# A change to a kernel

A Trainium2 kernel in raw Bass. Each change is traced through the code before it is run; then its result is given, and at the end why.

## The inputs

From the reference program:

~~~python
kernel_name = 'mk_hybrid_d1_jaxref_r8_20dd0f'
~~~

The reference program's inputs, by name, type and shape:

~~~text
L0_attn_a_x: float32 [16, 256, 128]
L0_attn_a_Wq: float32 [128, 128]
L0_attn_a_bq: float32 [128]
L0_attn_a_Wk: float32 [128, 128]
L0_attn_a_bk: float32 [128]
L0_attn_a_Wv: float32 [128, 128]
L0_attn_a_bv: float32 [128]
L0_attn_a_Wo: float32 [128, 128]
L0_attn_a_bo: float32 [128]
L0_attn_b_c_attn_w: float32 [128, 384]
L0_attn_b_c_attn_b: float32 [384]
L0_attn_b_c_proj_w: float32 [128, 128]
L0_attn_b_c_proj_b: float32 [128]
L0_ffn_gate_w: float32 [64, 128]
L0_ffn_gate_bias: float32 [64]
L0_ffn_Wg: float32 [64, 88, 128]
L0_ffn_Wu: float32 [64, 88, 128]
L0_ffn_Wd: float32 [64, 128, 88]
L0_ffn_Sg: float32 [176, 128]
L0_ffn_Su: float32 [176, 128]
L0_ffn_Sd: float32 [128, 176]
~~~

## The kernel

This version passes the check below. Parts that the changes do not touch are left out, as marked.

~~~python
from contextlib import ExitStack
import numpy as np
import concourse.bass as bass
from concourse import mybir
F32 = mybir.dt.float32
F32R = mybir.dt.float32r
F16 = mybir.dt.float16
BF16 = mybir.dt.bfloat16
I32 = mybir.dt.int32
ACT = mybir.ActivationFunctionType
ALU = mybir.AluOpType
AX = mybir.AxisListType
P = 128
D = 128
BATCH, SEQ = 16, 256
TOKENS = BATCH * SEQ
TILE = 512
NTILES = TOKENS // TILE
NSUB = TILE // P
HEADS, HD = 16, 8
QUADS = HEADS // 4
EXPERTS, INNER = 64, 88
GROUPS, GSIZE, TOP_GROUPS = 8, 8, 4
# ... lines 24 to 28 left out
NEG = -1.0e30
SCALE = 1.0 / float(np.sqrt(HD))
NSUBS = TOKENS // P
PAIRS = NSUBS // 2
U32 = mybir.dt.uint32
RUN = 4
TAIL = 2 * P
HALF = P // 2
SLOTS = 5
LOCAL = 304
LOCAL_PAD = 320
TILE_RUNS = 32
MTILES = 368
MGROUPS = MTILES // 4
DUMP = MTILES * TILE_RUNS
RUN_ROWS = DUMP + PAIRS * P
XS, WS, HS, TS = 64.0, 16.0, 16.0, 64.0
# ... lines 46 to 51 stand in the diff
    steps = [0]
    def then(ins):
        steps[0] += 1
        ins.then_inc(made, 1)
        pool.wait_ge(made, steps[0])
# ... lines 57 to 60 left out
    for h in range(2):
        t = quadrant(g.earlier, h, h)
        then(pool.memset(t, 1.0))
        then(pool.affine_select(out=t, in_=t, compare_op=ALU.is_gt, fill=0.0, base=0, pattern=[[1, EXPERTS]],
                                channel_multiplier=-1))
        then(pool.memset(quadrant(g.same_half, h, h), 1.0))
        for k in range(2):
            t = quadrant(g.same_expert, h, k)
            then(pool.memset(t, 1.0))
            then(pool.affine_select(out=t, in_=t, compare_op=ALU.is_equal, fill=0.0, base=0,
                                    pattern=[[-1, EXPERTS]], channel_multiplier=1))
    t = quadrant(g.first_half, 0, 1)
    then(pool.memset(t, 1.0))
    then(pool.affine_select(out=t, in_=t, compare_op=ALU.is_equal, fill=0.0, base=0, pattern=[[-1, EXPERTS]],
                            channel_multiplier=1))
    then(pool.memset(g.ones16[:], 1.0))
# ... lines 77 to 84 stand in the diff
    for k in (1, 3):
        then(pool.tensor_scalar(g.local_run[:, k:k + 1], g.local_run[:, 0:1], float(P), None, ALU.add))
    then(pool.tensor_scalar(g.local_run[:, 4:5], g.local_run[:, 0:1], float(HALF), -float(HALF), ALU.is_ge, ALU.mult))
# ... lines 88 to 91 left out
def layernorm(nc, g, tag, logits, constants=False):
    with ExitStack() as ctx:
        def sb(n, s, d=F32): return ctx.enter_context(nc.sbuf_tensor(f"{tag}_{n}", s, d))
        sem = g.sems(tag)
        sq, log, rstd = (sb(n, [P, 2, TILE]) for n in ("sq", "log", "rstd"))
        xn = sb("xn", [P, 3, TILE])
        iota = sb("iota", [P, MTILES], I32) if constants else None
        centre, var = g.bank[0:3], g.bank[3:4] if logits else g.bank[3:5]
        C, V = len(centre), len(var)
        centred, squared, var_ready, log_ready, rstd_ready, normed, hi_ready, lo_ready = (
# ... lines 102 to 106 left out
        block = ctx.enter_context(nc.Block())
# ... lines 108 to 154 left out
        def _(dve):
            for n in range(NTILES + 1):
# ... lines 157 to 163 left out
                if n >= 1:
# ... lines 165 to 168 left out
                    dve.scalar_tensor_tensor(g.xl[:, at], xn[:, m % 3, :], XS, g.xh[:, at], ALU.mult, ALU.subtract).then_inc(lo_ready, 1)
        @block.gpsimd
        def _(pool):
            for m in range(NTILES):
                pool.wait_ge(normed, m + 1)
                pool.tensor_scalar(g.xh[:, m * TILE:(m + 1) * TILE], xn[:, m % 3, :], XS, None, ALU.mult).then_inc(hi_ready, 1)
            if constants:
                moe_constants(pool, g, made, iota)
def routing(nc, g, tag):
    with ExitStack() as ctx:
# ... lines 179 to 235 stand in the diff
            def link(ins):
                steps[0] += 1
                ins.then_inc(chain, 1)
                dve.wait_ge(chain, steps[0])
# ... lines 240 to 254 stand in the diff
            link(dve.tensor_tensor(small2[:], small2[:], mid[:], ALU.max))
            bq = big2[:].rearrange("p (n two) -> p n two", two=2)
            sq_ = small2[:].rearrange("p (n two) -> p n two", two=2)
            link(dve.tensor_tensor(gscore[:], bq[:, :, 0], bq[:, :, 1], ALU.max))
            link(dve.tensor_tensor(mid[:, 0:NG], bq[:, :, 0], bq[:, :, 1], ALU.min))
# ... lines 260 to 361 stand in the diff
                if k >= 4:
                    pe.wait_ge(copied, k - 3)
                out = g.bank[k % 4].bitcast(F16)
                for b in range(4):
                    at = slice((4 * k + b) * P, (4 * k + b + 1) * P)
                    pe.transpose(out[:, 2 * b * P:(2 * b + 1) * P], g.xh[:, at], g.ident16[:])
# ... lines 368 to 381 stand in the diff
            pe.matmul(ps_first, g.first_half[:], runs[:], start=True, stop=True)
            for h in range(2):
# ... lines 384 to 415 stand in the diff
        def sb(n, s, d=F32): return ctx.enter_context(nc.sbuf_tensor(f"{tag}_{n}", s, d))
        sem = g.sems(tag)
        pick = sb("pick", [P, 4, RUN, LOCAL_PAD], F16)
# ... lines 419 to 423 left out
        (offsets_ready, pick_ready, rows_ready, sent_act, sent_dve, gate_up, silu_done, h_ready, hh_ready, hl_ready,
         down_done, added, nth4_ready) = (sem(n) for n in (
# ... lines 426 to 441 left out
        block = ctx.enter_context(nc.Block())
# ... lines 443 to 572 left out
        def _(pool):
            for k in range(K):
                q, c = divmod(k, SLOTS)
                wait_sent(pool, k)
                pool.indirect_dma_start(
                    out=g.x_table, out_offset=bass.IndirectOffsetOnAxis(ap=g.row[:, q, c:c + 1].bitcast(U32), axis=0),
                    in_=sent[:, k % 6, :], in_offset=None).then_inc(written[k % 6], 16)
            for k in range(6):
                pool.wait_ge(written[k], 16 * ((K - k + 5) // 6))
def experts(nc, g, tag):
    with ExitStack() as ctx:
# ... lines 584 to 590 stand in the diff
        y = [sb(f"y{k}", [P, 4, 2, D], F16) for k in range(4)]
        ps_T, ps_gate, ps_up, ps_out = ([g.bank[2 * k], g.bank[2 * k + 1]] for k in range(4))
        (turned, xT_ready, gate_done, up_done, silu_done, h_ready, hh_ready, hl_ready, down_done, y_ready) = (
            sem(n) for n in ("turned", "xT_ready", "gate_done", "up_done", "silu_done", "h_ready", "hh_ready",
                             "hl_ready", "down_done", "y_ready"))
        yh_ready = sem("yh_ready")
        loaded = [sem(f"loaded{k}") for k in range(4)]
        stored = [sem(f"stored{k}") for k in range(4)]
        G = MGROUPS
        block = ctx.enter_context(nc.Block())
        @block.sync
        def _(sp):
            def load(s):
# ... lines 604 to 612 stand in the diff
                if s + 4 < G:
                    sp.wait_ge(turned, s + 1)
                    load(s + 4)
                if s >= 4:
                    store(s - 4)
# ... lines 618 to 624 stand in the diff
            def part(tensor, start, n):
                return tensor[:].rearrange("p e c -> p (e c)")[:, bass.ds(start, n)]
# ... lines 627 to 648 left out
            for s in range(G + 3):
                if s < G:
# ... lines 651 to 659 left out
                    m.then_inc(turned, 1)
                if s >= 3:
                    address_out(s - 3)
                if 1 <= s <= G:
                    m_ = s - 1
                    pe.wait_ge(xT_ready, m_ + 1)
                    for ps, k, free, done in ((ps_gate, 0, silu_done, gate_done), (ps_up, 2, h_ready, up_done)):
# ... lines 667 to 673 stand in the diff
                        if s < G and k == 0:
                            read(s)
                        if s < G and k == 2:
                            address_in(s, (0, 1))
                if s >= 3:
                    m_ = s - 3
                    pe.wait_ge(hh_ready, m_ + 1)
                    pe.wait_ge(hl_ready, m_ + 1)
                    if m_ >= 2:
                        pe.wait_ge(y_ready, m_ - 1)
# ... lines 684 to 694 left out
        def _(act):
            for s in range(G + 2):
                if s < G:
# ... lines 698 to 704 stand in the diff
                    act.wait_ge(gate_done, m + 1)
                    if m >= 3:
                        act.wait_ge(hl_ready, m - 2)
                    act.activation(h[m % 3][:], ps_gate[m % 2][0:INNER, :], ACT.Silu, scale=1.0 / (XS * WS)).then_inc(silu_done, 1)
                if s >= 2:
# ... lines 710 to 713 left out
                    act.activation(hh[m % 3][:], h[m % 3][:], ACT.Copy).then_inc(hh_ready, 1)
        @block.vector
        def _(dve):
            for s in range(G + 4):
                if 1 <= s <= G:
# ... lines 719 to 721 left out
                    dve.scalar_tensor_tensor(h[m % 3][:], ps_up[m % 2][0:INNER, :], HS / (XS * WS), h[m % 3][:], ALU.mult,
                                             ALU.mult).then_inc(h_ready, 1)
                if s >= 4:
# ... lines 725 to 731 stand in the diff
                    dve.scalar_tensor_tensor(y[m % 4][:, :, 1, :], out, YS / (WS * HS), y[m % 4][:, :, 0, :], ALU.mult,
                                             ALU.subtract).then_inc(y_ready, 1)
        @block.gpsimd
        def _(pool):
            for m in range(G):
                pool.wait_ge(hh_ready, m + 1)
                pool.wait_ge(h_ready, m + 1)
                if m >= 3:
                    pool.wait_ge(down_done, m - 2)
                pool.tensor_tensor(hl[m % 3][:], h[m % 3][:], hh[m % 3][:], ALU.subtract).then_inc(hl_ready, 1)
def combine(nc, g, tag, out_dram):
    with ExitStack() as ctx:
        def sb(n, s, d=F32): return ctx.enter_context(nc.sbuf_tensor(f"{tag}_{n}", s, d))
        sem = g.sems(tag)
        rows = sb("rows", [P, 3, 2, RUN, 2, D], F16)
# ... lines 747 to 749 left out
        ps_tail = g.bank[0]
        ps_block = [g.psum[:, 512:1280], g.psum[:, 1536:2304]]
        ps_out = [g.bank[5 + k][:, 0:P] for k in range(3)]
        tail_made, block_made, tail_copied, block_copied, tail_back, block_back, tail_summed, summed, added, stored = (
            sem(n) for n in ("tail_made", "block_made", "tail_copied", "block_copied", "tail_back", "block_back",
                             "tail_summed", "summed", "added", "stored"))
        tail_read = [sem(f"tail_read{k}") for k in range(2)]
        read = [sem(f"read{k}") for k in range(6)]
        block = ctx.enter_context(nc.Block())
# ... lines 759 to 868 left out
            def _(sp):
                for n in range(NTILES):
                    at = slice(n * TILE, (n + 1) * TILE)
                    sp.wait_ge(added, NSUB * (n + 1))
                    sp.dma_start(out_dram[:, at], g.x_res[:, at]).then_inc(stored, 16)
                sp.wait_ge(stored, 16 * NTILES)
def flow_attention(nc, g, ins, tag):
    with ExitStack() as ctx:
        def sb(n, s, d=F32): return ctx.enter_context(nc.sbuf_tensor(f"{tag}_{n}", s, d))
        sem = g.sems(tag)
        w16 = sb("w16", [P, 2, 3 * D], F16)
        bias, bias_hi, bias16 = sb("bias", [33, 3 * D]), sb("bias_hi", [33, 3 * D], F16), sb("bias16", [33, 3 * D], F16)
# ... lines 881 to 910 left out
        N = NTILES
# ... lines 912 to 920 left out
        ZERO_PER = 12
        block = ctx.enter_context(nc.Block())
# ... lines 923 to 1076 left out
            def link(ins):
                steps[0] += 1
                ins.then_inc(chain, 1)
                dve.wait_ge(chain, steps[0])
# ... lines 1081 to 1202 left out
        def sb(n, s, d=F32): return ctx.enter_context(nc.sbuf_tensor(f"{tag}_{n}", s, d))
        sem = g.sems(tag)
        loaded, made, hi_ready, lo_ready, bias_sum = (sem(n) for n in ("loaded", "made", "hi_ready", "lo_ready", "bias_sum"))
        stacked = [sb(n, [P, QUADS, P]) for n in ("wq", "wk")]
        wv, bv = sb("wv", [P, D]), sb("bv", [P, 1])
        block = ctx.enter_context(nc.Block())
        heads = [w[:].rearrange("p h (i r d) -> p h i r d", r=4, d=HD)[:, :, :, 0, :] for w in stacked]
        @block.sync
        def _(sp):
            pairs = [(stacked[0][:], ins["wq_b"]), (stacked[1][:], ins["wk_b"]), (wv[:], ins["wv_b"]), (g.wo_b[:], ins["wo_b"]),
                     (g.bo_b[:], ins["bo_b"]), (bv[:], ins["bv_b"].rearrange("o d -> d o"))]
            for h in range(QUADS):
                for i in range(4):
                    at = h * 32 + i * HD
                    for k, name in enumerate(("bq_b", "bk_b")):
                        pairs.append((g.bqk[at:at + HD, k:k + 1], ins[name][32 * i:32 * i + HD, h:h + 1]))
            for dst, src in pairs:
                sp.dma_start(dst, src, allow_slow_non_contiguous=True).then_inc(loaded, 16)
            sp.wait_ge(loaded, 16 * len(pairs))
        @block.gpsimd
        def _(pool):
            k = [0]
            def then(ins):
                k[0] += 1
                ins.then_inc(made, 1)
                pool.wait_ge(made, k[0])
            then(pool.tensor_copy(g.ident_b[:], g.ident[:]))
            then(pool.memset(g.mask_key[:], 0.0))
            m = g.mask_key[:].rearrange("p (c k) -> p c k", k=P)[:, 0:3:2, :]
            then(pool.affine_select(out=m, in_=m, compare_op=ALU.is_ge, fill=NEG, base=0,
                                    pattern=[[0, 2], [-1, P]], channel_multiplier=1))
        @block.scalar
        def _(act):
            act.wait_ge(loaded, 16 * 38)
            for k in range(2):
                act.activation(g.w16[:, 0, k, :].rearrange("p (h i d) -> p h i d", h=QUADS, d=HD), heads[k], ACT.Copy, scale=WS)
            act.activation(g.w16[:, 0, 2, :], wv[:], ACT.Copy, scale=WS).then_inc(hi_ready, 1)
        @block.vector
        def _(dve):
            dve.wait_ge(hi_ready, 1)
            for k in range(2):
                hi, lo = (g.w16[:, n, k, :].rearrange("p (h i d) -> p h i d", h=QUADS, d=HD) for n in range(2))
                for h in range(QUADS):
                    dve.scalar_tensor_tensor(lo[:, h], heads[k][:, h], WS, hi[:, h], ALU.mult, ALU.subtract)
            dve.scalar_tensor_tensor(g.w16[:, 1, 2, :], wv[:], WS, g.w16[:, 0, 2, :], ALU.mult, ALU.subtract)
            dve.wait_ge(bias_sum, 1)
            dve.tensor_tensor(g.bo_sum[:], g.bank[0][:, 0:1], g.bo_b[:], ALU.add).then_inc(lo_ready, 1)
        @block.tensor
        def _(pe):
            pe.wait_ge(loaded, 16 * 38)
            pe.matmul(g.bank[0][:, 0:1], g.wo_b[:], bv[:], start=True, stop=True).then_inc(bias_sum, 1)
def softmax_attention(nc, g, tag):
    with ExitStack() as ctx:
        def sb(n, s, d=F32): return ctx.enter_context(nc.sbuf_tensor(f"{tag}_{n}", s, d))
        sem = g.sems(tag)
        q_st, k_st = sb("q_st", [P, 4, QUADS, SEQ], F16), sb("k_st", [P, 4, QUADS, SEQ], F16)
        plain = sb("plain", [P, 2, TILE])
        parts = sb("parts", [P, 2, 3, TILE], F16)
# ... lines 1261 to 1278 left out
        stored = [sem(f"stored{k}") for k in range(2)]
        loaded = [sem(f"loaded{k}") for k in range(4)]
        B = BATCH
        UNITS = 4 * B
        SLOTS = UNITS + 8 + 2 + 8
        block = ctx.enter_context(nc.Block())
# ... lines 1285 to 1309 left out
        place = {use: n for n, use in enumerate(uses)}
# ... lines 1311 to 1528 left out
        def _(dve):
# ... lines 1530 to 1558 left out
            for k in range(SLOTS):
                for half in range(2):
                    if k < UNITS:
# ... lines 1562 to 1570 left out
                        if h == 3 and half == 1:
# ... lines 1572 to 1575 left out
                            rows = maxrows[:, b % 2, :, :, :].rearrange("p t h (i r) -> p t (h i) r", r=32)
# ... lines 1577 to 1580 left out
def setup(nc, g, ins, tag, first):
    with ExitStack() as ctx:
        sem = g.sems(tag)
        loaded, made, inverted = sem("loaded"), sem("made"), sem("inverted")
        iota = ctx.enter_context(nc.sbuf_tensor(f"{tag}_iota", [P, 4 * 2 * HEADS], I32))
        normal_step, loads = [], []
        gate_hi, gate_lo = sem("gate_hi"), sem("gate_lo")
        block = ctx.enter_context(nc.Block())
# ... lines 1589 to 1596 stand in the diff
            for dst, src in pairs:
                sp.dma_start(dst, src).then_inc(loaded, 16)
            sp.wait_ge(loaded, 16 * len(pairs))
            loads.append(len(pairs))
        @block.gpsimd
        def _(pool):
            k = [0]
            def then(ins):
                k[0] += 1
                ins.then_inc(made, 1)
                pool.wait_ge(made, k[0])
# ... lines 1608 to 1611 left out
            then(pool.affine_select(out=g.ident[:], in_=g.ident_f[:], compare_op=ALU.is_equal, fill=0.0, base=0,
                                    pattern=[[-1, P]], channel_multiplier=1))
# ... lines 1614 to 1621 left out
        def _(dve):
            dve.wait_ge(made, normal_step[0])
            dve.reciprocal(g.inv_normal[:], g.normal[:]).then_inc(inverted, 1)
            dve.wait_ge(gate_hi, 1)
            dve.scalar_tensor_tensor(g.gate16[:, 1, :], g.gate_wT[:], WS, g.gate16[:, 0, :], ALU.mult, ALU.subtract).then_inc(gate_lo, 1)
        @block.scalar
        def _(act):
            act.wait_ge(loaded, 16 * loads[0])
            act.activation(g.gate16[:, 0, :], g.gate_wT[:], ACT.Copy, scale=WS).then_inc(gate_hi, 1)
def build(nc, ins, outT):
    with ExitStack() as ctx:
# ... lines 1633 to 1635 left out
        def sems(tag):
            def sem(n):
                g.held.append(nc.alloc_semaphore(name=f"{tag}_{n}"))
                return g.held[-1]
            return sem
        g.sems = sems
        def sb(n, s, d=F32): return ctx.enter_context(nc.sbuf_tensor(n, s, d))
# ... lines 1643 to 1655 stand in the diff
        g.sgu, g.sd = sb("sgu", [P, SHARED_UNITS, GUW], F16), sb("sd", [INNER, SHARED_UNITS, 2 * D], F16)
        g.x_table = nc.dram_tensor("x_table", [RUN_ROWS, RUN * 2 * D], F16, kind="Internal").ap()
        g.y_table = nc.dram_tensor("y_table", [RUN_ROWS, RUN * 2 * D], F16, kind="Internal").ap()
# ... lines 1659 to 1741 left out
    arrays, ins = {}, {}
    for name, a in lay_out(inputs).items():
        arrays[f"in_{name}_dram"] = a
        ins[name] = nc.dram_tensor(f"in_{name}_dram", a.shape, mybir.dt.from_np(a.dtype), kind="ExternalInput").ap()
# ... lines 1746 to 1749 left out
~~~

## The check

Each version is built for the chip and then run in the instruction-level simulator with its race detector on. The run must end, and the outputs must be finite and agree with the reference within bounds. A version can fail by a data race, a semaphore race, a deadlock, NaN or inf, wrong values, a read of memory that it has not written, or a refusal by the build. The simulator fills memory that was never written with NaN and refuses most reads of bytes that still belong to an earlier tile.

## Change 1, to the kernel above

~~~diff
--- before.py
+++ after.py
@@ -46,6 +46,7 @@
 GUW = 4 * INNER
 YS = 16.0
 ROUND = 12582912.0
+FAR = 1024
 class Shared:
     pass
 def moe_constants(pool, g, made, iota):
@@ -77,8 +78,10 @@
     then(pool.memset(g.tri16[:], 1.0))
     then(pool.affine_select(out=g.tri16[:], in_=g.tri16[:], compare_op=ALU.is_ge, fill=0.0, base=0,
                             pattern=[[1, P]], channel_multiplier=-1))
+    then(pool.affine_select(out=g.tri16[:], in_=g.tri16[:], compare_op=ALU.not_equal, fill=float(FAR), base=0,
+                            pattern=[[1, P]], channel_multiplier=-1))
     then(pool.iota(iota[:], pattern=[[1, MTILES]], base=0, channel_multiplier=0))
-    then(pool.tensor_copy(g.ramp[:], iota[:]))
+    then(pool.tensor_scalar(g.ramp[:], iota[:], 1.0, None, ALU.mult))
     then(pool.tensor_scalar(g.minus4[:], iota[:, 0:LOCAL_PAD], -float(RUN) / EXPERTS, None, ALU.mult))
     then(pool.iota(iota[:, 0:SLOTS], pattern=[[0, SLOTS]], base=0, channel_multiplier=1))
     then(pool.tensor_copy(g.local_run[:], iota[:, 0:SLOTS]))
@@ -179,57 +182,73 @@
         def sb(n, s, d=F32): return ctx.enter_context(nc.sbuf_tensor(f"{tag}_{n}", s, d))
         sem = g.sems(tag)
         N = NSUBS * EXPERTS
+        FIRST, SECOND = slice(0, N // 2), slice(N // 2, N)
         scores = g.scores
         choice = sb("choice", [P, N])
         work = sb("work", [P, N])
-        work2 = sb("work2", [P, N])
         halves = choice[:].bitcast(F16).rearrange("p (h q m) -> p h q m", h=2, m=P)
         NG = NSUBS * GROUPS
-        big1, small1 = sb("big1", [P, NG * 4]), work2
+        big1, small1 = sb("big1", [P, NG * 4]), sb("small1", [P, NG * 4])
         big2, small2 = sb("big2", [P, NG * 2]), sb("small2", [P, NG * 2])
         mid = sb("mid", [P, NG * 2])
-        gscore, rank = sb("gscore", [P, NG]), sb("rank", [P, NG])
+        gscore, ahead, chosen = sb("gscore", [P, NG]), sb("ahead", [P, NG]), sb("chosen", [P, NG])
+        beat4, beat2, beat1 = sb("beat4", [P, NSUBS, 4, 4]), sb("beat2", [P, NSUBS * 2, 2, 2]), sb("beat1", [P, NSUBS * 4])
+        need = sb("need", [P, GROUPS])
         top8 = sb("top8", [P, NSUBS, 8])
         total = sb("total", [P, NSUBS])
         picked = sb("picked", [P, N], F16)
-        nth = big1[:].bitcast(F16)
         (runs, before, ends, start4, both, upto, base, delta, block64) = (
             sb(n, [P, PAIRS]) for n in ("runs", "before", "ends", "start4", "both", "upto", "base", "delta", "block64"))
         tiles, tile0, tile1 = sb("tiles", [P, 1]), sb("tile0", [P, 1]), sb("tile1", [P, 1])
-        parts = sb("parts", [P, PAIRS, 2], F16)
+        parts = sb("parts", [P, PAIRS, 2, 2], F16)
+        owner_end = [t[:].bitcast(F16)[:, 0:4 * LOCAL_PAD].rearrange("p (q l) -> p q l", q=4) for t in (big1, small1)]
         passed = sb("passed", [EXPERTS, MTILES], F16)
         used = sb("used", [P, PAIRS])
-        found = sb("found", [P, PAIRS, SLOTS, 2])
-        where, over = sb("where", [P, PAIRS, SLOTS]), sb("over", [P, PAIRS])
-        (scored, chain, turned, copied, picked_ready, ranked, counted, runs_ready, nth_ready, nthT_ready, placed,
-         tiles_ready, tile0_ready, halves_ready, wT_ready, wT_copied, owner_ready, parts_ready, passed_ready,
-         passed_sum, found_ready, placed_by_half) = (
-             sem(n) for n in ("scored", "chain", "turned", "copied", "picked_ready", "ranked", "counted", "runs_ready",
-                              "nth_ready", "nthT_ready", "placed", "tiles_ready", "tile0_ready", "halves_ready",
-                              "wT_ready", "wT_copied", "owner_ready", "parts_ready", "passed_ready", "passed_sum",
-                              "found_ready", "placed_by_half"))
-        ps_rank = g.psum[:, 2048:4096]
+        where, tail, over = sb("where", [P, PAIRS, 4]), sb("tail", [P, PAIRS]), sb("over", [P, PAIRS])
+        (scored, chain, turned, copied, chosen_ready, masked, picked_ready, ranked, counted, runs_ready, start_ready,
+         place_ready, placed, tiles_ready, tile0_ready, weighed, hi_ready, halves_ready, wT_ready, wT_copied, owner_ready,
+         parts_ready, passed_ready, passed_sum, found_ready, placed_by_half) = (
+             sem(n) for n in ("scored", "chain", "turned", "copied", "chosen_ready", "masked", "picked_ready", "ranked",
+                              "counted", "runs_ready", "start_ready", "place_ready", "placed", "tiles_ready", "tile0_ready",
+                              "weighed", "hi_ready", "halves_ready", "wT_ready", "wT_copied", "owner_ready", "parts_ready",
+                              "passed_ready", "passed_sum", "found_ready", "placed_by_half"))
+        hi, lo = (halves[:, h, :, :].rearrange("p q m -> p (q m)") for h in range(2))
+        by_group = choice[:].rearrange("p (n e) -> p n e", e=GSIZE)
         ps_count = g.bank[0][:, 0:PAIRS]
         ps_before, ps_both, ps_first = (g.bank[1][:, k * PAIRS:(k + 1) * PAIRS] for k in range(3))
         ps_used = [g.bank[1][:, 3 * PAIRS:4 * PAIRS], g.bank[3][:, 0:PAIRS]]
         ps_tile0 = g.bank[2][:, 0:1]
         ps_passed = g.bank[3][0:1, 0:MTILES]
-        ps_found = [g.bank[6 + h][:, 0:PAIRS * 6] for h in range(2)]
+        ps_rank = g.psum[:, 2048:4096].rearrange("p (q t) -> p q t", t=P)
+        ps_found = g.bank[0][:, 0:PAIRS * 8].rearrange("p (q h c two) -> p q h c two", h=2, c=2, two=2)
+        ps_tail = g.bank[2][:, 0:PAIRS * 2].rearrange("p (q two) -> p q two", two=2)
         block = ctx.enter_context(nc.Block())
         @block.scalar
         def _(act):
             for k in range(4):
-                i = act.activation(scores[:, k * 512:(k + 1) * 512], g.bank[4 + k], ACT.Sigmoid, scale=1.0 / (XS * WS))
-                i.then_inc(scored, 1)
+                act.activation(scores[:, k * 512:(k + 1) * 512], g.bank[4 + k], ACT.Sigmoid,
+                               scale=1.0 / (XS * WS)).then_inc(scored, 1)
             for k in range(8):
                 act.wait_ge(turned, k + 1)
                 act.activation(g.xw[:, 4 * k:4 * k + 4, :].rearrange("p b c -> p (b c)"), g.bank[k % 4].bitcast(F16),
                                ACT.Copy).then_inc(copied, 1)
+            act.wait_ge(ranked, 2)
+            act.wait_ge(start_ready, 1)
+            for q in range(PAIRS):
+                act.activation(g.place[:, q, :], ps_rank[:, q, :], ACT.Identity, bias=start4[:, q:q + 1]).then_inc(place_ready, 1)
+            act.wait_ge(weighed, 1)
+            act.activation(hi, work[:], ACT.Copy).then_inc(hi_ready, 1)
             for h, dst in enumerate((g.w_hi, g.w_lo)):
                 for u in range(2):
                     act.wait_ge(wT_ready, 2 * h + u + 1)
                     act.activation(dst[:, 8 * u:8 * u + 8, :].rearrange("p q t -> p (q t)"),
-                                   g.bank[(6 + u, u)[h]].bitcast(F16), ACT.Copy).then_inc(wT_copied, 1)
+                                   g.bank[4 + 2 * h + u].bitcast(F16), ACT.Copy).then_inc(wT_copied, 1)
+        @block.gpsimd
+        def _(pool):
+            pool.wait_ge(chosen_ready, 1)
+            n = NG // 2
+            pool.tensor_tensor(by_group[:, n:, :], by_group[:, n:, :], chosen[:, n:].unsqueeze(2).to_broadcast([P, n, GSIZE]),
+                               ALU.mult).then_inc(masked, 1)
         @block.vector
         def _(dve):
             steps = [0]
@@ -240,15 +259,23 @@
             def rounded(out, src):
                 link(dve.tensor_scalar(out, src, ROUND, None, ALU.add))
                 link(dve.tensor_scalar(out, out, ROUND, None, ALU.subtract))
-            dve.wait_ge(scored, 4)
+            for k in range(GROUPS):
+                i = dve.memset(need[:, k:k + 1], TOP_GROUPS - 0.5 - (4 * (k // 4) + 2 * (k // 2 % 2) + k % 2))
+            dve.memset(parts[:], 0.0)
+            link(i)
             c3 = choice[:].rearrange("p (s e) -> p s e", e=EXPERTS)
-            link(dve.tensor_tensor(c3, scores[:].rearrange("p (s e) -> p s e", e=EXPERTS),
-                                   g.gate_bias[:].unsqueeze(1).to_broadcast([P, NSUBS, EXPERTS]), ALU.add))
+            s3 = scores[:].rearrange("p (s e) -> p s e", e=EXPERTS)
+            n = NSUBS // 4
+            for k in range(4):
+                dve.wait_ge(scored, k + 1)
+                i = dve.tensor_tensor(c3[:, k * n:(k + 1) * n, :], s3[:, k * n:(k + 1) * n, :],
+                                      g.gate_bias[:].unsqueeze(1).to_broadcast([P, n, EXPERTS]), ALU.add)
+            link(i)
             pair = choice[:].rearrange("p (n two) -> p n two", two=2)
             link(dve.tensor_tensor(big1[:], pair[:, :, 0], pair[:, :, 1], ALU.max))
-            link(dve.tensor_tensor(small1[:, 0:NG * 4], pair[:, :, 0], pair[:, :, 1], ALU.min))
+            link(dve.tensor_tensor(small1[:], pair[:, :, 0], pair[:, :, 1], ALU.min))
             bp = big1[:].rearrange("p (n two) -> p n two", two=2)
-            sp_ = small1[:, 0:NG * 4].rearrange("p (n two) -> p n two", two=2)
+            sp_ = small1[:].rearrange("p (n two) -> p n two", two=2)
             link(dve.tensor_tensor(big2[:], bp[:, :, 0], bp[:, :, 1], ALU.max))
             link(dve.tensor_tensor(mid[:], bp[:, :, 0], bp[:, :, 1], ALU.min))
             link(dve.tensor_tensor(small2[:], sp_[:, :, 0], sp_[:, :, 1], ALU.max))
@@ -260,102 +287,113 @@
             link(dve.tensor_tensor(mid[:, NG:2 * NG], sq_[:, :, 0], sq_[:, :, 1], ALU.max))
             link(dve.tensor_tensor(mid[:, 0:NG], mid[:, 0:NG], mid[:, NG:2 * NG], ALU.max))
             link(dve.tensor_tensor(gscore[:], gscore[:], mid[:, 0:NG], ALU.add))
-            gs = gscore[:].rearrange("p (s n) -> p s n", n=GROUPS)
-            other = gs.unsqueeze(2).to_broadcast([P, NSUBS, GROUPS, GROUPS])
-            own = gs.unsqueeze(3).to_broadcast([P, NSUBS, GROUPS, GROUPS])
-            w4 = work[:].rearrange("p (s a b) -> p s a b", a=GROUPS, b=GROUPS)
-            v4 = work2[:].rearrange("p (s a b) -> p s a b", a=GROUPS, b=GROUPS)
-            link(dve.tensor_tensor(v4, other, own, ALU.is_equal))
-            tie = g.lower8[:].unsqueeze(1).to_broadcast([P, NSUBS, GROUPS * GROUPS])
-            v3 = work2[:].rearrange("p (s e) -> p s e", e=EXPERTS)
-            link(dve.tensor_tensor(v3, v3, tie, ALU.mult))
-            link(dve.tensor_tensor(w4, other, own, ALU.is_gt))
-            link(dve.tensor_tensor(work[:], work[:], work2[:], ALU.add))
-            link(dve.tensor_reduce(rank[:], work[:].rearrange("p (n b) -> p n b", b=GROUPS), AX.X, ALU.add))
-            link(dve.tensor_scalar(rank[:], rank[:], TOP_GROUPS - 0.5, None, ALU.is_lt))
-            cg = choice[:].rearrange("p (n e) -> p n e", e=GSIZE)
-            link(dve.tensor_tensor(cg, cg, rank[:].unsqueeze(2).to_broadcast([P, NG, GSIZE]), ALU.mult))
-            for k in range(NSUBS):
-                i = dve.max(top8[:, k, :], choice[:, k * EXPERTS:(k + 1) * EXPERTS])
-            link(i)
-            for k in range(NSUBS):
-                e = slice(k * EXPERTS, (k + 1) * EXPERTS)
-                i = dve.match_replace(work[:, e], top8[:, k, :], choice[:, e], NEG)
-            link(i)
-            dve.tensor_scalar(picked[:], work[:], NEG / 2, None, ALU.is_lt).then_inc(picked_ready, 1)
+            by4 = gscore[:].rearrange("p (s h k) -> p s h k", h=2, k=4)
+            a4 = ahead[:].rearrange("p (s h k) -> p s h k", h=2, k=4)
+            shape = [P, NSUBS, 4, 4]
+            link(dve.tensor_tensor(beat4[:], by4[:, :, 1, :].unsqueeze(2).to_broadcast(shape),
+                                   by4[:, :, 0, :].unsqueeze(3).to_broadcast(shape), ALU.is_gt))
+            link(dve.tensor_reduce(a4[:, :, 0, :], beat4[:], AX.X, ALU.add))
+            link(dve.tensor_reduce(a4[:, :, 1, :], beat4[:].rearrange("p s a b -> p s b a"), AX.X, ALU.add, negate=True))
+            by2 = gscore[:].rearrange("p (n h k) -> p n h k", h=2, k=2)
+            a2 = ahead[:].rearrange("p (n h k) -> p n h k", h=2, k=2)
+            shape = [P, NSUBS * 2, 2, 2]
+            link(dve.tensor_tensor(beat2[:], by2[:, :, 1, :].unsqueeze(2).to_broadcast(shape),
+                                   by2[:, :, 0, :].unsqueeze(3).to_broadcast(shape), ALU.is_gt))
+            for k in range(2):
+                link(dve.tensor_tensor(a2[:, :, 0, :], a2[:, :, 0, :], beat2[:, :, :, k], ALU.add))
+                link(dve.tensor_tensor(a2[:, :, 1, :], a2[:, :, 1, :], beat2[:, :, k, :], ALU.subtract))
+            by1 = gscore[:].rearrange("p (n k) -> p n k", k=2)
+            a1 = ahead[:].rearrange("p (n k) -> p n k", k=2)
+            link(dve.tensor_tensor(beat1[:], by1[:, :, 1], by1[:, :, 0], ALU.is_gt))
+            link(dve.tensor_tensor(a1[:, :, 0], a1[:, :, 0], beat1[:], ALU.add))
+            link(dve.tensor_tensor(a1[:, :, 1], a1[:, :, 1], beat1[:], ALU.subtract))
+            dve.tensor_tensor(chosen[:].rearrange("p (s k) -> p s k", k=GROUPS), ahead[:].rearrange("p (s k) -> p s k", k=GROUPS),
+                              need[:].unsqueeze(1).to_broadcast([P, NSUBS, GROUPS]), ALU.is_lt).then_inc(chosen_ready, 1)
+            dve.wait_ge(chosen_ready, 1)
+            n = NG // 2
+            link(dve.tensor_tensor(by_group[:, 0:n, :], by_group[:, 0:n, :],
+                                   chosen[:, 0:n].unsqueeze(2).to_broadcast([P, n, GSIZE]), ALU.mult))
+            for half, cols in enumerate((FIRST, SECOND)):
+                if half:
+                    dve.wait_ge(masked, 1)
+                blocks = range(half * PAIRS, (half + 1) * PAIRS)
+                for k in blocks:
+                    i = dve.max(top8[:, k, :], choice[:, k * EXPERTS:(k + 1) * EXPERTS])
+                link(i)
+                for k in blocks:
+                    e = slice(k * EXPERTS, (k + 1) * EXPERTS)
+                    i = dve.match_replace(work[:, e], top8[:, k, :], choice[:, e], NEG)
+                link(i)
+                dve.tensor_scalar(picked[:, cols], work[:, cols], NEG / 2, None, ALU.is_lt).then_inc(picked_ready, 1)
+            dve.wait_ge(picked_ready, 2)
             link(dve.scalar_tensor_tensor(work[:], work[:], NEG / 2, scores[:], ALU.is_lt, ALU.mult))
             w3 = work[:].rearrange("p (s e) -> p s e", e=EXPERTS)
-            link(dve.tensor_reduce(total[:], w3, AX.X, ALU.add))
-            link(dve.tensor_scalar(total[:], total[:], 1e-20, None, ALU.add))
-            link(dve.reciprocal(total[:], total[:]))
-            link(dve.tensor_scalar(total[:], total[:], 2.5 * TS, None, ALU.mult))
             dve.wait_ge(counted, 1)
             link(dve.tensor_scalar(runs[:], ps_count, 1.0 / RUN, 0.5 - 0.5 / RUN, ALU.mult, ALU.add))
             link(dve.tensor_scalar(runs[:], runs[:], ROUND, None, ALU.add))
             dve.tensor_scalar(runs[:], runs[:], ROUND, None, ALU.subtract).then_inc(runs_ready, 1)
-            dve.wait_ge(picked_ready, 1)
-            dve.wait_ge(ranked, 1)
-            dve.tensor_tensor(nth, picked[:], ps_rank, ALU.mult).then_inc(nth_ready, 1)
+            link(dve.tensor_reduce(total[:], w3, AX.X, ALU.add))
             dve.wait_ge(runs_ready, 1)
             dve.wait_ge(placed_by_half, 1)
-            link(dve.tensor_copy(before[:], ps_before))
-            link(dve.tensor_tensor(ends[:], ps_before, runs[:], ALU.add))
-            link(dve.tensor_scalar(start4[:], ps_before, float(RUN), -1.0, ALU.mult, ALU.add))
+            dve.tensor_scalar(start4[:], ps_before, float(RUN), -float(FAR), ALU.mult, ALU.add).then_inc(start_ready, 1)
             link(dve.tensor_copy(both[:], ps_both))
-            for h in range(2):
-                own = slice(h * HALF, (h + 1) * HALF)
-                link(dve.tensor_copy(used[own, :], ps_used[h][own, :]))
             link(dve.tensor_tensor_scan(upto[:], g.ones[:, 0:PAIRS], both[:], 0.0, ALU.mult, ALU.add))
             link(dve.tensor_scalar(tiles[:], upto[:, PAIRS - 1:PAIRS], 1.0 / TILE_RUNS, 0.5 - 0.5 / TILE_RUNS, ALU.mult, ALU.add))
             link(dve.tensor_scalar(tiles[:], tiles[:], ROUND, None, ALU.add))
             dve.tensor_scalar(tiles[:], tiles[:], ROUND, None, ALU.subtract).then_inc(tiles_ready, 1)
+            link(dve.tensor_scalar(total[:], total[:], 1e-20, None, ALU.add))
+            link(dve.reciprocal(total[:], total[:]))
+            link(dve.tensor_scalar(total[:], total[:], 2.5 * TS, None, ALU.mult))
+            dve.tensor_tensor(w3, w3, total[:].unsqueeze(2).to_broadcast([P, NSUBS, EXPERTS]), ALU.mult).then_inc(weighed, 1)
+            link(dve.tensor_copy(before[:], ps_before))
+            link(dve.tensor_tensor(ends[:], ps_before, runs[:], ALU.add))
             link(dve.tensor_tensor(base[:], upto[:], both[:], ALU.subtract))
             link(dve.tensor_tensor(base[:], ps_first, base[:], ALU.add))
-            dve.tensor_tensor(base[:], base[:], before[:], ALU.subtract).then_inc(placed, 1)
-            link(dve.tensor_tensor(w3, w3, total[:].unsqueeze(2).to_broadcast([P, NSUBS, EXPERTS]), ALU.mult))
-            hi, lo = (halves[:, h, :, :].rearrange("p q m -> p (q m)") for h in range(2))
-            link(dve.tensor_copy(hi, work[:]))
-            dve.tensor_tensor(lo, work[:], hi, ALU.subtract).then_inc(halves_ready, 1)
+            link(dve.tensor_tensor(base[:], base[:], before[:], ALU.subtract))
+            for h in range(2):
+                own = slice(h * HALF, (h + 1) * HALF)
+                i = dve.tensor_copy(used[own, :], ps_used[h][own, :])
+            i.then_inc(placed, 1)
+            dve.wait_ge(placed, 1)
+            link(dve.tensor_tensor(over[:], g.local_run[:, 4:5].to_broadcast([P, PAIRS]), used[:], ALU.is_ge))
+            link(dve.tensor_scalar(over[:], over[:], 65536.0, g.local_run[:, 4:5], ALU.mult, ALU.add))
             dve.wait_ge(tiles_ready, 1)
-            dve.wait_ge(placed, 1)
             dve.wait_ge(tile0_ready, 1)
-            link(dve.tensor_scalar(tile0[:], ps_tile0, float(TILE_RUNS), None, ALU.mult))
             link(dve.tensor_tensor(tile1[:], ps_tile0, tiles[:], ALU.add))
             dve.tensor_scalar(passed[:], g.ramp[0:EXPERTS, :], tile1[0:EXPERTS, 0:1], None, ALU.is_ge).then_inc(passed_ready, 1)
+            link(dve.tensor_scalar(tile0[:], ps_tile0, float(TILE_RUNS), None, ALU.mult))
             link(dve.tensor_scalar(delta[:], base[:], tile0[:, 0:1], None, ALU.add))
             link(dve.tensor_scalar(block64[:], delta[:], 1.0 / 64, None, ALU.mult))
             rounded(block64[:], block64[:])
-            link(dve.tensor_copy(parts[:, :, 0], block64[:]))
-            dve.scalar_tensor_tensor(parts[:, :, 1], block64[:], -64.0, delta[:], ALU.mult, ALU.add).then_inc(parts_ready, 1)
-            for q in range(PAIRS):
-                i = dve.tensor_scalar(g.owner[:, q, :], g.ramp[:, 0:LOCAL_PAD], before[:, q:q + 1], None, ALU.is_ge)
-            link(i)
-            for q in range(PAIRS):
-                i = dve.scalar_tensor_tensor(g.owner[:, q, :], g.ramp[:, 0:LOCAL_PAD], ends[:, q:q + 1], g.owner[:, q, :],
-                                             ALU.is_lt, ALU.mult)
-            i.then_inc(owner_ready, 1)
-            dve.wait_ge(nthT_ready, 1)
-            turned_nth = g.psum[:, 2048:3072].bitcast(F16).rearrange("p (q t) -> p q t", t=P)
-            dve.tensor_tensor(g.place[:], turned_nth, start4[:].unsqueeze(2).to_broadcast([P, PAIRS, P]), ALU.add)
+            for h in range(2):
+                own = slice(h * HALF, (h + 1) * HALF)
+                dve.tensor_copy(parts[own, :, h, 0], block64[own, :])
+                i = dve.scalar_tensor_tensor(parts[own, :, h, 1], block64[own, :], -64.0, delta[own, :], ALU.mult, ALU.add)
+            i.then_inc(parts_ready, 1)
+            dve.wait_ge(weighed, 1)
+            dve.wait_ge(hi_ready, 1)
+            dve.tensor_tensor(lo, work[:], hi, ALU.subtract).then_inc(halves_ready, 1)
+            for u in range(4):
+                of = range(4 * u, 4 * u + 4)
+                if u >= 2:
+                    dve.wait_ge(owner_ready, u - 1)
+                for q in of:
+                    dve.tensor_scalar(g.owner[:, q, :], g.ramp[:, 0:LOCAL_PAD], before[:, q:q + 1], None, ALU.is_ge)
+                    i = dve.tensor_scalar(owner_end[u % 2][:, q % 4, :], g.ramp[:, 0:LOCAL_PAD], ends[:, q:q + 1], None, ALU.is_lt)
+                link(i)
+                own = g.owner[:, 4 * u:4 * u + 4, :]
+                dve.tensor_tensor(own, own, owner_end[u % 2], ALU.mult).then_inc(owner_ready, 1)
             dve.wait_ge(passed_sum, 1)
             for k, width in enumerate((INNER, D)):
                 dve.tensor_scalar(g.expert[0:1, k:2 * MTILES:2], ps_passed, float(EXPERTS - 1), float(width), ALU.min, ALU.mult)
             dve.wait_ge(found_ready, 1)
-            for h in range(2):
-                own = slice(h * HALF, (h + 1) * HALF)
-                at = ps_found[h].rearrange("p (q c two) -> p q c two", c=3, two=2)
-                dve.tensor_copy(found[:, :, 2 * h:2 * h + 2, :], at[:, :, 0:2, :])
-                i = dve.tensor_copy(found[own, :, 4, :], at[own, :, 2, :])
-            link(i)
-            pair = found[:].rearrange("p q c two -> p (q c) two")
-            link(dve.scalar_tensor_tensor(where[:].rearrange("p q c -> p (q c)"), pair[:, :, 0], 64.0, pair[:, :, 1], ALU.mult, ALU.add))
-            lr = g.local_run[:].unsqueeze(1).to_broadcast([P, PAIRS, SLOTS])
-            link(dve.tensor_tensor(where[:], where[:], lr, ALU.add))
-            last = where[:, :, 4]
-            dve.tensor_copy(g.row[:, :, 0:4], where[:, :, 0:4])
-            link(dve.tensor_tensor(over[:], g.local_run[:, 4:5].to_broadcast([P, PAIRS]), used[:], ALU.is_ge))
-            link(dve.scalar_tensor_tensor(last, over[:], 65536.0, last, ALU.mult, ALU.add))
-            dve.tensor_tensor(g.row[:, :, 4], last, g.spare_run[:], ALU.min)
+            at = ps_found.rearrange("p q h c two -> p (q h c) two")
+            link(dve.tensor_scalar(where[:].rearrange("p q c -> p (q c)"), at[:, :, 0], 64.0, None, ALU.mult))
+            link(dve.tensor_tensor(where[:].rearrange("p q c -> p (q c)"), where[:].rearrange("p q c -> p (q c)"), at[:, :, 1], ALU.add))
+            dve.tensor_tensor(g.row[:, :, 0:4], where[:], g.local_run[:, 0:4].unsqueeze(1).to_broadcast([P, PAIRS, 4]), ALU.add)
+            link(dve.scalar_tensor_tensor(tail[:], ps_tail[:, :, 0], 64.0, over[:], ALU.mult, ALU.add))
+            link(dve.tensor_tensor(tail[:], tail[:], ps_tail[:, :, 1], ALU.add))
+            dve.tensor_tensor(g.row[:, :, 4], tail[:], g.spare_run[:], ALU.min)
         @block.tensor
         def _(pe):
             for k in range(8):
@@ -368,14 +406,18 @@
                     m = pe.transpose(out[:, (2 * b + 1) * P:(2 * b + 2) * P], g.xl[:, at], g.ident16[:])
                 m.then_inc(turned, 1)
             pe.wait_ge(scored, 4)
-            pe.wait_ge(picked_ready, 1)
             pe.wait_ge(copied, 8)
-            for q in range(PAIRS):
-                m = pe.matmul(g.bank[0][:, q:q + 1], picked[:, q * P:(q + 1) * P], g.ones16[:, 0:1], start=True, stop=True)
-            m.then_inc(counted, 1)
-            for k in range(4):
-                m = pe.matmul(g.bank[4 + k], g.tri16[:], picked[:, k * 512:(k + 1) * 512], start=True, stop=True)
-            m.then_inc(ranked, 1)
+            for half in range(2):
+                pairs_of = range(half * PAIRS // 2, (half + 1) * PAIRS // 2)
+                pe.wait_ge(picked_ready, half + 1)
+                for q in pairs_of:
+                    m = pe.matmul(g.bank[0][:, q:q + 1], picked[:, q * P:(q + 1) * P], g.ones16[:, 0:1], start=True, stop=True)
+                if half:
+                    m.then_inc(counted, 1)
+                else:
+                    for q in pairs_of:
+                        m = pe.matmul(ps_rank[:, q, :], picked[:, q * P:(q + 1) * P], g.tri16[:], start=True, stop=True)
+                    m.then_inc(ranked, 1)
             pe.wait_ge(runs_ready, 1)
             pe.matmul(ps_before, g.earlier[:], runs[:], start=True, stop=True)
             pe.matmul(ps_both, g.same_expert[:], runs[:], start=True, stop=True)
@@ -384,32 +426,35 @@
                 half = slice(h * EXPERTS, (h + 1) * EXPERTS)
                 m = pe.matmul(ps_used[h], g.ones[half, :], runs[half, :], start=True, stop=True)
             m.then_inc(placed_by_half, 1)
-            pe.wait_ge(nth_ready, 1)
-            for q in range(PAIRS):
-                m = pe.transpose(g.bank[4 + q // 8].bitcast(F16)[:, (q % 8) * P:(q % 8 + 1) * P], nth[:, q * P:(q + 1) * P], g.ident16[:])
-            m.then_inc(nthT_ready, 1)
+            for q in range(PAIRS // 2, PAIRS):
+                m = pe.matmul(ps_rank[:, q, :], picked[:, q * P:(q + 1) * P], g.tri16[:], start=True, stop=True)
+            m.then_inc(ranked, 1)
             pe.wait_ge(tiles_ready, 1)
             pe.matmul(ps_tile0, g.earlier[:], tiles[:], start=True, stop=True).then_inc(tile0_ready, 1)
-            pe.wait_ge(halves_ready, 1)
+            pe.wait_ge(passed_ready, 1)
             pe.wait_ge(placed, 1)
+            pe.matmul(ps_passed, g.ones16[0:EXPERTS, 0:1], passed[:], start=True, stop=True).then_inc(passed_sum, 1)
             for h in range(2):
+                if h == 0:
+                    pe.wait_ge(hi_ready, 1)
+                else:
+                    pe.wait_ge(halves_ready, 1)
                 for q in range(PAIRS):
-                    m = pe.transpose(g.bank[(6 + q // 8, q // 8)[h]].bitcast(F16)[:, (q % 8) * P:(q % 8 + 1) * P],
-                                     halves[:, h, q, :], g.ident16[:])
+                    bank = 4 + 2 * h + q // 8
+                    if q % 8 == 0:
+                        pe.wait_ge(place_ready, 4 * (bank - 3))
+                    m = pe.transpose(g.bank[bank].bitcast(F16)[:, (q % 8) * P:(q % 8 + 1) * P], halves[:, h, q, :], g.ident16[:])
                     if q % 8 == 7:
                         m.then_inc(wT_ready, 1)
-            pe.wait_ge(passed_ready, 1)
-            pe.matmul(ps_passed, g.ones16[0:EXPERTS, 0:1], passed[:], start=True, stop=True).then_inc(passed_sum, 1)
             pe.wait_ge(parts_ready, 1)
-            pe.wait_ge(owner_ready, 1)
-            pe.wait_ge(wT_copied, 2)
-            for b in range(NSUBS):
-                half = slice((b % 2) * EXPERTS, (b % 2 + 1) * EXPERTS)
-                for c in range(3):
-                    k = 2 * (3 * (b // 2) + c)
-                    out = ps_found[b % 2][half if c == 2 else slice(0, P), k:k + 2]
-                    runs_of = slice(c * P, c * P + (HALF if c == 2 else P))
-                    m = pe.matmul(out, g.owner[half, b // 2, runs_of], parts[half, b // 2, :], start=True, stop=True)
+            for q in range(PAIRS):
+                if q % 4 == 0:
+                    pe.wait_ge(owner_ready, q // 4 + 1)
+                for c in range(2):
+                    pe.matmul(ps_found[:, q, :, c, :], g.owner[:, q, c * P:(c + 1) * P], parts[:, q, :, :], start=True, stop=True)
+                for h in range(2):
+                    half = slice(h * EXPERTS, (h + 1) * EXPERTS)
+                    m = pe.matmul(ps_tail[half, q, :], g.owner[half, q, TAIL:LOCAL_PAD], parts[half, q, h, :], start=True, stop=True)
             m.then_inc(found_ready, 1)
 def dispatch(nc, g, tag):
     with ExitStack() as ctx:
@@ -584,7 +629,7 @@
         def sb(n, s, d=F32): return ctx.enter_context(nc.sbuf_tensor(f"{tag}_{n}", s, d))
         sem = g.sems(tag)
         xg = [sb(f"xg{k}", [P, RUN * 2 * D], F16) for k in range(4)]
-        xT = [sb(f"xT{k}", [P, 2, RUN, P], F16) for k in range(3)]
+        xT = [sb(f"xT{k}", [P, 2, P, RUN], F16) for k in range(3)]
         h = [sb(f"h{k}", [INNER, TILE]) for k in range(3)]
         hh = [sb(f"hh{k}", [INNER, TILE], F16) for k in range(3)]
         hl = [sb(f"hl{k}", [INNER, TILE], F16) for k in range(3)]
@@ -604,9 +649,8 @@
                 sp.dma_start(xg[s % 4][:], g.x_table[s * P:(s + 1) * P, :]).then_inc(loaded[s % 4], 16)
             def store(s):
                 sp.wait_ge(y_ready, s + 1)
-                rows = g.y_table[s * P:(s + 1) * P, :].rearrange("(i r) (j d) -> j r i d", r=TILE_RUNS, d=2 * D)
-                for j in range(RUN):
-                    sp.dma_start(rows[j], y[s % 4][j * TILE_RUNS:(j + 1) * TILE_RUNS, :, :, :].rearrange("r i h d -> r i (h d)")).then_inc(stored[s % 4], 16)
+                rows = g.y_table[s * P:(s + 1) * P, :].rearrange("(i r) (j d) -> (r j) i d", r=TILE_RUNS, d=2 * D)
+                sp.dma_start(rows, y[s % 4][:].rearrange("p i h d -> p i (h d)")).then_inc(stored[s % 4], 16)
             for s in range(4):
                 load(s)
             for s in range(G):
@@ -618,7 +662,7 @@
             for s in range(G - 4, G):
                 store(s)
             for k in range(4):
-                sp.wait_ge(stored[k], 16 * RUN * (G // 4))
+                sp.wait_ge(stored[k], 16 * (G // 4))
         @block.tensor
         def _(pe):
             at = [None] * G
@@ -667,7 +711,7 @@
                         if m_ >= 2:
                             pe.wait_ge(free, m_ - 1)
                         for i in range(4):
-                            x = xT[m_ % 3][:, :, :, i * TILE_RUNS:(i + 1) * TILE_RUNS]
+                            x = xT[m_ % 3][:, :, i * TILE_RUNS:(i + 1) * TILE_RUNS, :].rearrange("p h r j -> p h (r j)")
                             w = into[m_][i]
                             m = three(ps[m_ % 2][0:INNER, i * P:(i + 1) * P], w[k], w[k + 1], x[:, 0], x[:, 1])
                         m.then_inc(done, 1)
@@ -698,7 +742,7 @@
                     act.wait_ge(turned, s + 1)
                     if s >= 3:
                         act.wait_ge(up_done, s - 2)
-                    act.activation(xT[s % 3][:].rearrange("p h j r -> p (h j r)"), ps_T[s % 2].bitcast(F16),
+                    act.activation(xT[s % 3][:], ps_T[s % 2].bitcast(F16).rearrange("p (h j r) -> p h r j", h=2, j=RUN),
                                    ACT.Copy).then_inc(xT_ready, 1)
                 if 1 <= s <= G:
                     m = s - 1
@@ -725,7 +769,7 @@
                     m = s - 4
                     dve.wait_ge(down_done, m + 1)
                     if m >= 4:
-                        dve.wait_ge(stored[m % 4], 16 * RUN * (m // 4))
+                        dve.wait_ge(stored[m % 4], 16 * (m // 4))
                     out = ps_out[m % 2].rearrange("p (i d) -> p i d", d=D)
                     dve.tensor_scalar(y[m % 4][:, :, 0, :], out, YS / (WS * HS), None, ALU.mult).then_inc(yh_ready, 1)
                     dve.wait_ge(yh_ready, m + 1)
@@ -1589,8 +1633,7 @@
         @block.sync
         def _(sp):
             pairs = [(g.x_res[:], ins["xT"]), (g.gate_wT[:], ins["gate_wT"]),
-                     (g.gate_bias[:], ins["gate_bias"].partition_broadcast(P)),
-                     (g.lower8[:], ins["lower8"].partition_broadcast(P))] if first else []
+                     (g.gate_bias[:], ins["gate_bias"].partition_broadcast(P))] if first else []
             pairs += [
                      (g.wqkv_a[:], ins["wqkv_a"]), (g.wo_a[:], ins["wo_a"]),
                      (g.bo_a[:], ins["bo_a"])]
@@ -1643,13 +1686,13 @@
         g.psum = ctx.enter_context(nc.psum_tensor("psum", [P, 8 * 512], F32))
         g.bank = [g.psum[:, k * 512:(k + 1) * 512] for k in range(8)]
         g.x_res = sb("x_res", [P, TOKENS])
-        g.gate_wT, g.gate_bias, g.lower8 = sb("gate_wT", [P, EXPERTS]), sb("gate_bias", [P, EXPERTS]), sb("lower8", [P, 64])
+        g.gate_wT, g.gate_bias = sb("gate_wT", [P, EXPERTS]), sb("gate_bias", [P, EXPERTS])
         g.wo_b, g.bo_b = sb("wo_b", [P, D]), sb("bo_b", [P, 1])
         g.ones, g.ones_d, g.ident, g.ident16, g.ln_eps = sb("ones", [P, P]), sb("ones_d", [P, P]), sb("ident", [P, P]), sb("ident16", [P, P], F16), sb("ln_eps", [P, 1])
         g.earlier, g.same_expert, g.first_half, g.same_half = (sb(n, [P, P]) for n in ("earlier", "same_expert", "first_half", "same_half"))
         g.centre, g.gate16 = sb("centre", [P, P]), sb("gate16", [P, 2, EXPERTS], F16)
         g.ones16, g.tri16 = sb("ones16", [P, P], F16), sb("tri16", [P, P], F16)
-        g.ramp, g.minus4 = sb("ramp", [P, MTILES]), sb("minus4", [P, LOCAL_PAD], F16)
+        g.ramp, g.minus4 = sb("ramp", [P, MTILES], F16), sb("minus4", [P, LOCAL_PAD], F16)
         g.local_run, g.spare_run = sb("local_run", [P, SLOTS]), sb("spare_run", [P, PAIRS])
         g.gu = [sb(f"gu{k}", [P, EXPERTS, INNER], F16) for k in range(4)]
         g.wd = [sb(f"wd{k}", [INNER, EXPERTS, D], F16) for k in range(2)]
~~~

### Trace

1. The diff, in order.
   - `FAR = 1024`; `tri16` gets a second `affine_select` (`not_equal`); `ramp` is made by `tensor_scalar` into F16.
   - Routing buffers: `work2`, `rank`, `nth`, `found` go; `small1`, `ahead`, `chosen`, `beat4/2/1`, `need`, `tail` and `owner_end` (over `big1`, `small1`) come. `parts` becomes [P,16,2,2].
   - PSUM: `ps_found` is in bank 0, `ps_tail` in bank 2, `ps_rank` in banks 4 to 7.
   - ACT makes `place` and `hi`; Pool masks half of `choice`; DVE and PE are reordered with new semaphores.
   - Experts: `xT` is [P,2,P,RUN] and each store is one DMA, with counts `16 * (G // 4)`.
   - `lower8` goes from setup and build.

2. Constants. `tri16[p,i]` is 1 for i>=p. `not_equal` on i-p keeps everything except the diagonal, which becomes 1024, exact in F16. `ramp` reaches 367, exact in F16, and `minus4` was already made by the same Pool instruction from the same `iota`.

3. Rank values. The matmul gives `ps_rank[m,t]` = picked tokens before t, plus 1024 if t itself is picked. With `start4 = 4*before - 1024`, a picked token gets 4*before + rank from 0, the old value. An unpicked one gets at most 4*before + 127 - 1024, where the old code gave 4*before - 1. Could that match a run? For a run l>=before of that expert, subtracting 4l leaves at most -897, outside 0..3. Magnitudes stay under 2048, so F16 holds them. The comparison in dispatch is among the left-out lines.

4. Group choice. For group k, stored `ahead` = (later groups strictly greater) - (earlier groups beaten by k). The true rank adds k, and `4*(k//4)+2*(k//2%2)+k%2` equals k. So `ahead < 3.5 - k` is rank < 3.5, with ties to the lower index, as before. Indices: `beat4[s,a,b]` is high[b] > low[a]; X reduces b for low, and the transposed negated reduce takes a for high. `beat2[:,:,:,k]` adds over b and `beat2[:,:,k,:]` subtracts over a. Both halves of `ahead` are written by the reduces before any in-place add. The Trainium skill does not say what `negate` does; negating the input or the output of a sum gives the same number.

5. `link(i)` after `memset(parts[:])` sits on the last `need` memset, one instruction earlier. Is `parts` left unordered? VectorE is strict FIFO and many later links pass before `parts` is rewritten; PE reads it only after `parts_ready`. That closes it.

6. Score chunks. `scored` k+1 covers columns 512k to 512k+511, which are 8 blocks of 64, matching `n = NSUBS // 4`. Only the last add is linked; it is the last in the FIFO.

7. Masking. DVE takes groups 0..127 (columns 0..1023) and Pool takes 128..255 (columns 1024..2047). Pool waits `chosen_ready`, and DVE waits `masked` before block 16. Pool operands are all SBUF. Bytes are disjoint, so the two run safely together.

8. PE counting. Half 0 waits `picked_ready` 1 for q=0..7 (columns 0..1023) and half 1 waits 2. `counted` is incremented on the last count, q=15. Ranks of q 0..7 fill banks 4 and 5, q 8..15 banks 6 and 7; the wait `scored, 4` clears the sigmoid reads, and `copied, 8` frees bank 0. `ranked` reaches 2 only after the second set. Each matmul is a complete `start=True` group, so clearing the bank's bits harms no open sum.

9. ACT. It waits `ranked` 2 and `start_ready` 1, does 16 `place` writes, then waits `weighed` before overwriting the first half of `choice` with `hi`. Are DVE reads of `choice` finished? Each half's `match_replace` is linked and `weighed` comes later. DVE's `lo` waits `hi_ready`.

10. Transposes. bank = 4+2h+q//8, with waits `4*(bank-3)` = 4, 8, 12, 16, exactly the `place` reads of that bank. Eight F16 transposes fill 1024 slots, one bank. `wT_ready` 1..4 match ACT's order and `g.bank[4 + 2 * h + u]`.

11. Cycle check. DVE emits `runs_ready`; PE gives `placed_by_half`, then second ranks; DVE gives `start_ready`, `tiles_ready`, `weighed`, `placed`; PE gives `tile0_ready`; DVE gives `passed_ready`, `parts_ready`; ACT gives `hi_ready`; DVE gives `halves_ready`, then `owner_ready` 1..4; PE gives `found_ready`. Every wait looks back along this chain, so no loop remains.

12. Banks 1 to 3. PE writes `ps_passed` in bank 3 after `placed`, which sits on the last `used` copy reading bank 3. `ps_tail` reuses bank 2 after `parts_ready`, behind the two `ps_tile0` reads. `ps_found` reuses bank 0 after the count was read for `runs`.

13. Owner. At u=2, `big1` is rewritten after `owner_ready` 1 and at u=3 `small1` after 2. 4*320 = 1280 F16 fits in 2048. The max/min tree is finished by then. PE waits q//4+1.

14. Found. `parts` is block diagonal, so `ps_found[l,q,h,c,:]` holds half h only; columns are 16*8 = 128. `local_run` columns 0..3 go in order (h,c). VectorE may take only one PSUM tensor: the old form now appears as two instructions, each with one. The tail adds `over`, already 65536*flag + local_run; it equals the old sum before `min`.

15. Do the two `ps_tail` matmuls collide? They use row tiles 0-63 and 64-127 and both hit bank 2. The Trainium skill's PSUM page measures the error for different row tiles in one bank × quadrant, while also quoting a vendor rule for the whole bank. Here h=0 writes partitions 0-63 and h=1 writes 64-127, so the quadrants are disjoint; the old code put its overlapping 128-partition outputs in two banks. This is the least certain place.

16. Experts. ACT reads (h j r) as h r j; `x` is then contiguous columns r*4+j, so down output partition is r*4+j. The store merges (r j): j stride 256, r stride 1024 = 4*256, a valid merge matching `y` [128,4,256]. G=92: 23 stores per slot, 16*23 at the end; the reuse wait 16*(m//4) is 16 at m=4.

17. Space. Removing `work2` (8192), `found` (640), `lower8` (256) and half of `ramp` (736) offsets the roughly 8.9 KB added. `loaded` counts `len(pairs)`, so dropping `lower8` keeps the wait consistent.

18. No printed line gives a fault. The riskiest new access is the pair of `ps_tail` writes in bank 2, closed by the disjoint quadrants of `ps_tail[half, q, :]`; next is the new negative `place` in left-out dispatch lines. The forecast is a pass.

Verdict before the run: it passes the check (chance of passing: 77 in 100).

### Result

The version passed the check. It also gave the right result on a Trainium2 chip.

## Why change 1 passed

A near version failed with a data race:

~~~text
RaceCondition: Single-core race (core 0)
WRITE(moe1_route_work) without proper synchronization with prior op READ(moe1_route_work) which is DVE instruction #315, but this WRITE is only synchronized with DVE instructions through #314.
[cut]
~~~

From that version to this one:

~~~diff
--- before.py
+++ after.py
@@ -326,4 +326,5 @@
                 link(i)
                 dve.tensor_scalar(picked[:, cols], work[:, cols], NEG / 2, None, ALU.is_lt).then_inc(picked_ready, 1)
+            dve.wait_ge(picked_ready, 2)
             link(dve.scalar_tensor_tensor(work[:], work[:], NEG / 2, scores[:], ALU.is_lt, ALU.mult))
             w3 = work[:].rearrange("p (s e) -> p s e", e=EXPERTS)
~~~

The place most easily broken is the in-place rewrite of `work`. For the second half, `dve.tensor_scalar(picked[:, cols], work[:, cols], NEG / 2, None, ALU.is_lt)` reads `work`. It increments `picked_ready` without a `link`. The next compute instruction, `scalar_tensor_tensor(work[:], work[:], ...)`, overwrites all of `work`. `dve.wait_ge(picked_ready, 2)` puts the completion of both reads before that write.

The near version lacks only this wait. Its message says the write is synchronized through DVE #314 but not with the read #315. Likely #314 is the last `match_replace`, covered by `link(i)`, and #315 the second-half `picked` read. The message gives the rule: DVE program order alone did not cover this write after a read.

The kernel before the change had the same adjacent pair without a wait. There the read and the write covered the whole tile with one pattern. That likely protected it.

The Trainium skill's VectorE page describes a pipeline flush between DVE ops, but adds that a next op that is not held starts earlier and that the flush does not make a read-after-write safe. The near version on the chip: not run.

The trace in hindsight. The forecast was right. No step decided this access: step 9 checks `choice` against the later `hi` write, but no step takes up the rewrite of `work` after the two `picked` reads, nor names `dve.wait_ge(picked_ready, 2)` on DVE. The pass was therefore reached without closing the risk that the near version shows.

The result answers the doubt of step 15 for this run, without disproving the quoted vendor rule: the two `ps_tail` matmuls, on partitions 0-63 and 64-127 of bank 2, ran clean in the simulator and gave the right result on the chip. It also settles step 3's doubt for these inputs; that step and step 18 rested on left-out dispatch lines about the negative `place` values.

To carry over. When a whole-tile DVE read is split into halves and the tile is then overwritten in place, check that the overwrite waits for the completion of the last half's read; a link on the instruction before that read does not cover it.
